# A change to a kernel

A Trainium2 kernel in raw Bass for eight cores. Each change is traced through the code before it is run; then its result is given, and at the end why.

## The inputs

From the reference program:

~~~python
kernel_name = 'mk_prb_d1_jaxref_1024_f81179'
def setup_inputs(seed: int = 0):
    np.random.seed(seed)
    _w = jnp.asarray
    def _L0_attn_setup():
        import jax, jax.numpy as jnp
        import numpy as np
        H = 16
        EPS = 1e-12
        def _l2norm(t):
            n = jnp.sqrt(jnp.sum(t * t, axis=-1, keepdims=True))
            return t / jnp.maximum(n, EPS)
        key = jax.random.key(seed)
        ks = jax.random.split(key, 7)
        B, L, D = (2, 2048, 1024)
        s = 0.02
        return {'x': jax.random.normal(ks[0], (B, L, D), dtype=jnp.float32), 'Wq': jax.random.normal(ks[1], (D, D), dtype=jnp.float32) * s, 'Wk': jax.random.normal(ks[2], (D, D), dtype=jnp.float32) * s, 'Wv': jax.random.normal(ks[3], (D, D), dtype=jnp.float32) * s, 'Wo': jax.random.normal(ks[4], (D, D), dtype=jnp.float32) * s, 'Wb': jax.random.normal(ks[5], (D, H), dtype=jnp.float32) * s, 'bb': jnp.zeros((H,), dtype=jnp.float32)}
    _L0_attn_in = _L0_attn_setup()
    def _L0_ffn_setup():
        import jax, jax.numpy as jnp
        import numpy as np
        MAX_VAL = 100.0
        key = jax.random.key(seed)
        k1, k2, k3 = jax.random.split(key, 3)
        B, S, D_IN, D_OUT = (4, 8192, 1024, 1024)
        x = jax.random.normal(k1, (B, S, D_IN), dtype=jnp.float32)
        weights = jax.random.normal(k2, (D_OUT, D_IN), dtype=jnp.float32)
        scale = jnp.ones((D_OUT,), dtype=jnp.float32)
        bias = jax.random.normal(k3, (D_OUT,), dtype=jnp.float32)
        return {'x': x, 'weights': weights, 'scale': scale, 'bias': bias}
    _L0_ffn_in = _L0_ffn_setup()
    _d = {
        "L0_attn_x": _L0_attn_in["x"],
        "L0_attn_Wq": _L0_attn_in["Wq"],
        "L0_attn_Wk": _L0_attn_in["Wk"],
        "L0_attn_Wv": _L0_attn_in["Wv"],
        "L0_attn_Wo": _L0_attn_in["Wo"],
        "L0_attn_Wb": _L0_attn_in["Wb"],
        "L0_attn_bb": _L0_attn_in["bb"],
        "L0_ffn_weights": _L0_ffn_in["weights"],
        "L0_ffn_scale": _L0_ffn_in["scale"],
        "L0_ffn_bias": _L0_ffn_in["bias"],
    }
    _x0 = _d["L0_attn_x"]
    _d["L0_attn_x"] = jax.random.normal(jax.random.fold_in(jax.random.key(seed), 1), (16, 2048, 1024), dtype=_x0.dtype)
    del _x0
    return _d
~~~

## The kernel

This version passes the check below. Parts that the changes do not touch are left out, as marked.

~~~python
import numpy as np
import concourse.bass as bass
import concourse.mybir as mybir
from concourse.bass_utils import run_bass_kernel_spmd
F32 = mybir.dt.float32
BF16 = mybir.dt.bfloat16
AF = mybir.ActivationFunctionType
ALU = mybir.AluOpType
AX = mybir.AxisListType
D = 1024
H = 16
DH = 64
NT = D // 128
PAIRS = H // 2
TL = 128
LN_EPS = 1e-5
L2_EPS = 1e-12
CLIP = 100.0
LEAD = 4
XS = 4
XNS = 2
XTS = 5
KS = 5
QS = 4
OS = 6
CS = 2
def mixed(t):
    if t <= LEAD:
        return []
    if t < LEAD + 4:
        u = t - LEAD - 1
        return [2 * u, 2 * u + 1]
    return [t - 2]
def bank_tables(ntl):
    number, bank_of, before, latest = {}, {}, {}, {}
    def add(key, bank, name, count):
        number[key] = len(number)
        bank_of[key] = bank
        before[key] = latest.get(bank)
        latest[bank] = (name, count)
    def first(kind, name, t):
        for j in range(2):
            add((kind, t, j), 2 * t + j, name, 2 * t + j + 1)
    rot = [0]
    def turn(key, name, count):
        add(key, rot[0] % 7, name, count)
        rot[0] += 1
    def pair(kind, name, t):
        for j in range(2):
            turn((kind, t, j), name, 2 * t + j + 1)
    add(("x", 0), 4, "x_turned", 1)
    add(("x", 1), 5, "x_turned", 2)
    add(("f", 0), 4, "scale_ev", 1)
    add(("f", 1), 5, "scale_ev", 2)
# ... lines 55 to 69 left out
    def score(t):
        for i in range(4):
            turn(("s", t, i), "masked", 4 * t + i + 1)
    def context(t):
        for half in range(2):
            turn(("c", t, half), "ctx_ev", 2 * t + half + 1)
    last = ntl - 1
    turn(("b", LEAD), "z_done", 2)
    pair("k", "kh_done", LEAD)
    pair("q", "qh_done", LEAD)
    turn(("v", LEAD, 0), "v_ev", 2 * LEAD + 1)
    turn(("b", LEAD + 1), "z_done", 3)
    turn(("v", LEAD, 1), "v_ev", 2 * LEAD + 2)
    score(0)
    pair("y", "y_ev", LEAD)
    for t in range(LEAD + 1, last):
        a = mixed(t)[-1]
        early = t < LEAD + 4
        s = a if early else t - 1
        score(s)
        context(s - 1)
        pair("k", "kh_done", t)
        pair("q", "qh_done", t)
        turn(("b", t + 1), "z_done", t + 1 - LEAD + 2)
        if early:
            pair("w", "w_add", s - 1)
        pair("v", "v_ev", t)
# ... lines 97 to 100 left out
        pair("w", "w_add", a)
    score(last - 1)
    context(last - 2)
    pair("k", "kh_done", last)
    pair("q", "qh_done", last)
    pair("v", "v_ev", last)
    pair("w", "w_add", last - 2)
# ... lines 108 to 116 left out
def build_program(NB=2, L=2048):
    CH = L // TL
    NTL = NB * CH
    LAST = NTL - 1
    nc = bass.Bass("TRN2", target_bir_lowering=False)
    x_hbm = nc.dram_tensor("x", [NB * L, D], F32, kind="ExternalInput").ap()
    wq_hbm = nc.dram_tensor("wq", [D, D], F32, kind="ExternalInput").ap()
    wk_hbm = nc.dram_tensor("wk", [D, D], F32, kind="ExternalInput").ap()
    wv_hbm = nc.dram_tensor("wv", [D, D], F32, kind="ExternalInput").ap()
    wo_hbm = nc.dram_tensor("wo", [D, D], F32, kind="ExternalInput").ap()
    wb_hbm = nc.dram_tensor("wb", [128, NT * H], F32, kind="ExternalInput").ap()
    bb_hbm = nc.dram_tensor("bb", [1, H], F32, kind="ExternalInput").ap()
    wfT_hbm = nc.dram_tensor("wfT", [D, D], F32, kind="ExternalInput").ap()
    fsc_hbm = nc.dram_tensor("fsc", [1, D], F32, kind="ExternalInput").ap()
    fbi_hbm = nc.dram_tensor("fbi", [1, D], F32, kind="ExternalInput").ap()
    out_hbm = nc.dram_tensor("out", [NB * L, D], F32, kind="ExternalOutput").ap()
    Wq = nc.alloc_sbuf_tensor("Wq", [128, NT * D], BF16)
    Wk = nc.alloc_sbuf_tensor("Wk", [128, NT * D], BF16)
    Wv = nc.alloc_sbuf_tensor("Wv", [128, NT * D], BF16)
    Wo = nc.alloc_sbuf_tensor("Wo", [128, NT * D], BF16)
    Wf = nc.alloc_sbuf_tensor("Wf", [128, NT * D], BF16)
    Wb = nc.alloc_sbuf_tensor("Wb", [128, NT * H], BF16)
    bb = nc.alloc_sbuf_tensor("bb_all", [128, H], F32)
    bias = nc.alloc_sbuf_tensor("bias_all", [128, D], F32)
    scale = nc.alloc_sbuf_tensor("scale_all", [128, D], BF16)
    ident = nc.alloc_sbuf_tensor("ident", [128, TL], BF16)
    mask = nc.alloc_sbuf_tensor("mask", [128, TL], BF16)
    iota = nc.alloc_sbuf_tensor("iota", [128, TL], F32)
    eps = nc.alloc_sbuf_tensor("eps", [128, 1], F32)
    xf = nc.alloc_sbuf_tensor("xf", [128, XS * D], F32)
    xn = nc.alloc_sbuf_tensor("xn", [128, XNS * D], BF16)
    xnT = nc.alloc_sbuf_tensor("xnT", [128, XTS * D], BF16)
    kh = nc.alloc_sbuf_tensor("kh", [128, KS * D], BF16)
    kT = nc.alloc_sbuf_tensor("kT", [128, KS * D], BF16)
    qh = nc.alloc_sbuf_tensor("qh", [128, QS * D], BF16)
    qT = nc.alloc_sbuf_tensor("qT", [128, KS * D], BF16)
    vt = nc.alloc_sbuf_tensor("vt", [128, KS * D], BF16)
    sT = nc.alloc_sbuf_tensor("sT", [128, 2 * D], BF16)
    ctxT = nc.alloc_sbuf_tensor("ctxT", [128, CS * D], BF16)
    Sb = nc.alloc_sbuf_tensor("Sb", [128, 2 * 512], BF16)
    outt = nc.alloc_sbuf_tensor("outt", [128, OS * D], F32)
    sq = nc.alloc_sbuf_tensor("sq", [128, 2 * 512], F32)
    bn = nc.alloc_sbuf_tensor("bn", [128, 12], F32)
    mv = nc.alloc_sbuf_tensor("mv", [128, 4 * 2], F32)
    lnv = nc.alloc_sbuf_tensor("lnv", [128, 4], F32)
    rstd = nc.alloc_sbuf_tensor("rstd", [128, 4], F32)
    nmr = nc.alloc_sbuf_tensor("nmr", [128, 4], F32)
    zb = nc.alloc_sbuf_tensor("zb", [128, LEAD * H], F32)
    ez = nc.alloc_sbuf_tensor("ez", [128, LEAD * H], F32)
    lz = nc.alloc_sbuf_tensor("lz", [128, LEAD * H], F32)
    beta = nc.alloc_sbuf_tensor("beta", [128, LEAD * H], F32)
    ssk = nc.alloc_sbuf_tensor("ssk", [128, 2 * H], F32)
    lnk = nc.alloc_sbuf_tensor("lnk", [128, 2 * H], F32)
    rk = nc.alloc_sbuf_tensor("rk", [128, 2 * H], F32)
    fk = nc.alloc_sbuf_tensor("fk", [128, 2 * H], F32)
    ssq = nc.alloc_sbuf_tensor("ssq", [128, 2 * H], F32)
    lnq = nc.alloc_sbuf_tensor("lnq", [128, 2 * H], F32)
    rq = nc.alloc_sbuf_tensor("rq", [128, 2 * H], F32)
    pS = nc.alloc_psum_tensor("pS", [128, 512], F32)
    pB = [nc.alloc_psum_tensor(f"pB{i}", [128, 512], F32) for i in range(7)]
    banks = [p[:, :] for p in pB] + [pS[:, :]]
    fill, bank_of, before = bank_tables(NTL)
    def new_sem(name):
        return nc.alloc_semaphore(name=name)
# ... lines 181 to 184 left out
    wk_landed = [new_sem(f"wk_landed{i}") for i in range(NT)]
    wq_landed = [new_sem(f"wq_landed{i}") for i in range(NT)]
    wv_landed = [new_sem(f"wv_landed{i}") for i in range(NT)]
    wo_landed = [new_sem(f"wo_landed{i}") for i in range(NT)]
    wf_landed = [new_sem(f"wf_landed{i}") for i in range(NT)]
    wb_landed = new_sem("wb_landed")
    bb_landed = new_sem("bb_landed")
    bias_row_landed = new_sem("bias_row_landed")
    scale_row_landed = new_sem("scale_row_landed")
    bias_parts = new_sem("bias_parts")
    x_added = [new_sem(f"x_added{i}") for i in range(OS)]
    stored = [new_sem(f"stored{i}") for i in range(OS)]
    bank_full = new_sem("bank_full")
# ... lines 198 to 206 left out
    guard_k = new_sem("guard_k")
# ... lines 208 to 217 left out
    sq_done = new_sem("sq_done")
# ... lines 219 to 221 left out
    frees = {n: new_sem(n) for n in ("x_turned", "z_done", "kh_done", "qh_done", "v_ev", "y_ev", "w_add", "scale_ev", "bias_ev",
                                      "masked", "ctx_ev")}
# ... lines 224 to 227 left out
    def slot(buf, t, n, c0=0, c1=D):
        return buf[:, (t % n) * D + c0:(t % n) * D + c1]
    def turns(t, n, first=0):
        return 16 * len(range(first + (t - first) % n, t + 1, n))
    def bank(key):
        return banks[bank_of[key]]
    def beta_count(t):
        return 1 if t < LEAD else t - LEAD + 2
    def last_in_batch(t):
        return t % CH == CH - 1
    def pe_program(pe):
        def claim(key):
            if before[key] is not None:
                name, count = before[key]
                pe.wait_ge(frees[name], count)
            return bank(key)
        def xnT_ready(t):
            if t < LEAD:
                pe.wait_ge(frees["x_turned"], t + 1)
            else:
                pe.wait_ge(xnT_landed[t % XTS], turns(t, XTS, LEAD))
        def turn_x(t):
            pe.wait_ge(affine, t + 1)
            dst = bank(("x", t)).bitcast(BF16)
            for i in range(NT):
                ins = pe.transpose(dst[:, i * 128:i * 128 + 128], slot(xn, t, XNS, i * 128, i * 128 + 128),
                                   ident[:, :])
            ins.then_inc(bank_full, 1)
        def slices(kind, W, tiles, there=None):
# ... lines 257 to 271 left out
        def spread_scale():
            pe.wait_ge(ident_done, 2)
            pe.wait_ge(scale_row_landed, 16)
            for j in range(2):
                pe.matmul(claim(("f", j)), ones_row, scale_row[:, j * 512:j * 512 + 512],
                          start=True, stop=True).then_inc(bank_full, 1)
        def spread_bias(j):
            pe.wait_ge(bias_parts, 5)
            b = claim(("g", j))
            for i in range(3):
                ins = pe.matmul(b, ones_row, bias_row[i][:, j * 512:j * 512 + 512], start=(i == 0), stop=(i == 2))
            ins.then_inc(bank_full, 1)
        def value_slice(di):
            if di == 3:
                spread_scale()
            if di >= 4 and di - 2 < LEAD:
                turn_x(di - 2)
            if di >= 6:
                spread_bias(di - 6)
            pe.wait_ge(wv_landed[di], 16)
        def ffn_slice(di):
            pe.wait_ge(sign_done, di + 1)
        def key_slice(di):
            pe.wait_ge(wk_landed[di], 16)
        def first_keys():
            for lo, hi in ((0, 5), (5, NT)):
                for t in range(2):
                    for di in range(lo, hi):
                        if t == 0:
                            key_slice(di)
                        for j in range(2):
                            key = ("k", t, j)
                            if di == 0:
                                claim(key)
                            ins = pe.matmul(bank(key), slot(xnT, t, XTS, di * 128, di * 128 + 128),
                                            Wk[:, di * D + j * 512:di * D + j * 512 + 512],
                                            start=(di == 0), stop=(di == NT - 1))
                            if di == NT - 1:
                                ins.then_inc(bank_full, 1)
        def query_slice(di):
            pe.wait_ge(wq_landed[di], 16)
        def first_betas():
            b = claim(("b", 0))
            pe.wait_ge(wb_landed, 16)
            for t in range(LEAD):
                for di in range(NT):
                    ins = pe.matmul(b[:, t * H:(t + 1) * H], slot(xnT, t, XTS, di * 128, di * 128 + 128),
                                    Wb[:, di * H:(di + 1) * H], start=(di == 0), stop=(di == NT - 1))
            ins.then_inc(bank_full, 1)
        def beta_logits(t):
            b = claim(("b", t))
            xnT_ready(t)
            for di in range(NT):
                ins = pe.matmul(b[:, 0:H], slot(xnT, t, XTS, di * 128, di * 128 + 128),
                                Wb[:, di * H:(di + 1) * H], start=(di == 0), stop=(di == NT - 1))
            ins.then_inc(bank_full, 1)
        def project(kind, W, t, j, ahead=None, at=2):
            b = claim((kind, t, j))
            for di in range(NT):
                if di == at and ahead is not None:
                    group_ready(*ahead)
                if di == 6 and ahead is not None:
                    queries_turned(ahead[0])
                ins = pe.matmul(b, slot(xnT, t, XTS, di * 128, di * 128 + 128),
                                W[:, di * D + j * 512:di * D + j * 512 + 512],
                                start=(di == 0), stop=(di == NT - 1))
            ins.then_inc(bank_full, 1)
        def mix_half(t, j, ahead=None):
            b = claim(("w", t, j))
            for c in range(PAIRS):
                p = 2 * (c % 4) + c // 4
                if c == 2 and ahead is not None:
                    group_ready(*ahead)
                if c == 6 and ahead is not None:
                    queries_turned(ahead[0])
                if j == 0 and c % 4 == 0:
                    pe.wait_ge(frees["ctx_ev"], 2 * t + c // 4 + 1)
                if t == 0 and j == 0:
                    pe.wait_ge(wo_landed[p], 16)
                ins = pe.matmul(b, slot(ctxT, t, CS, c * 128, c * 128 + 128),
                                Wo[:, p * D + j * 512:p * D + j * 512 + 512],
                                start=(c == 0), stop=(c == PAIRS - 1))
            ins.then_inc(bank_full, 1)
        def mix(t, ahead=None):
            mix_half(t, 0)
            mix_half(t, 1, ahead)
# ... lines 358 to 371 left out
        def queries_turned(s):
            if s is not None:
                pe.wait_ge(qT_landed[s % KS], turns(s, KS))
        def scores(t):
            for half in range(2):
                into = [bank(("s", t, 2 * half)), bank(("s", t, 2 * half + 1))]
                for i in range(4):
                    c0 = (t % KS) * D + (4 * half + i) * 128
                    for h01 in range(2):
                        rows = slice(64 * h01, 64 * h01 + 64)
                        for k01 in range(2):
                            ins = pe.matmul(into[h01][64 * k01:64 * k01 + 64, i * 128:(i + 1) * 128],
                                            kT[rows, c0 + 64 * k01:c0 + 64 * k01 + 64], qT[rows, c0:c0 + 128],
                                            start=True, stop=True)
                        if i == 3:
                            ins.then_inc(bank_full, 1)
        def context(t):
            first = t % CH == 0
            into = [bank(("c", t, 0)), claim(("c", t, 1))]
            if not first:
                for i in range(4):
                    for half in range(2):
                        p = 2 * i + half
                        for h01 in range(2):
                            head = slice(64 * h01, 64 * h01 + 64)
                            rows = slice(64 * (h01 ^ half), 64 * (h01 ^ half) + 64)
                            s0 = ((t - 1) % 2) * 512 + p * 64
                            c0 = (t % KS) * D + p * 128
                            pe.matmul(into[half][rows, i * 128:(i + 1) * 128], Sb[head, s0:s0 + 64],
                                      qT[head, c0:c0 + 128], start=(i == 0), stop=True, skip_group_check=True)
            for half in range(2):
                for i in range(4):
                    p = 2 * i + half
                    for h01 in range(2):
                        rows = slice(64 * (h01 ^ half), 64 * (h01 ^ half) + 64)
                        v0 = (t % KS) * D + p * 128 + 64 * h01
                        s0 = (p // 4) * D + h01 * 512 + (p % 4) * 128
                        ins = pe.matmul(into[half][rows, i * 128:(i + 1) * 128], vt[:, v0:v0 + 64],
                                        sT[:, s0:s0 + 128], start=(first and i == 0), stop=True, skip_group_check=True)
                ins.then_inc(bank_full, 1)
            if last_in_batch(t):
                return
            for p in range(PAIRS):
                for h01 in range(2):
                    rows = slice(64 * h01, 64 * h01 + 64)
                    c0 = (t % KS) * D + p * 128 + 64 * h01
                    ins = pe.matmul(pS[rows, 64 * p:64 * p + 64], kh[:, c0:c0 + 64], vt[:, c0:c0 + 64],
                                    start=False, stop=True, skip_group_check=True)
            ins.then_inc(state_full, 1)
# ... lines 421 to 439 left out
            project("q", Wq, t, 0)
            project("q", Wq, t, 1)
        t = LEAD
        beta_logits(t)
        project("k", Wk, t, 0)
        project("k", Wk, t, 1)
        project("q", Wq, t, 0)
        project("q", Wq, t, 1)
        project("v", Wv, t, 0)
        beta_logits(t + 1)
        project("v", Wv, t, 1, (0, None), at=6)
        scores(0)
        project("y", Wf, t, 0)
        project("y", Wf, t, 1, (1, 0))
        for t in range(LEAD + 1, LEAD + 4):
            u, a = mixed(t)
            scores(a)
            context(u)
            project("k", Wk, t, 0)
            project("k", Wk, t, 1)
            project("q", Wq, t, 0)
            project("q", Wq, t, 1)
            beta_logits(t + 1)
            mix(u)
            project("v", Wv, t, 0)
            project("v", Wv, t, 1, (a + 1, a))
# ... lines 466 to 470 left out
        for t in range(LEAD + 4, LAST):
            scores(t - 1)
            context(t - 2)
            project("k", Wk, t, 0)
            project("k", Wk, t, 1)
            project("q", Wq, t, 0)
            project("q", Wq, t, 1)
            beta_logits(t + 1)
            project("v", Wv, t, 0)
            project("v", Wv, t, 1)
            project("y", Wf, t, 0)
            project("y", Wf, t, 1)
            mix(t - 2, (t, t - 1))
        scores(LAST - 1)
        context(LAST - 2)
        project("k", Wk, LAST, 0)
        project("k", Wk, LAST, 1)
        project("q", Wq, LAST, 0)
        project("q", Wq, LAST, 1)
        project("v", Wv, LAST, 0)
# ... lines 491 to 500 left out
    def act_program(act):
        steps = [0]
        def settle(ins):
            steps[0] += 1
            ins.then_inc(act_step, 1)
            act.wait_ge(act_step, steps[0])
        def rstd_of(t):
            c = t % 4
            act.wait_ge(stats_done, t + 1)
            settle(act.activation(lnv[:, c:c + 1], mv[:, 2 * c + 1:2 * c + 2], AF.Ln, bias=eps[:, :]))
            act.activation(rstd[:, c:c + 1], lnv[:, c:c + 1], AF.Exp, scale=-0.5).then_inc(rstd_done, 1)
        def normalise(t):
            c = t % 4
            act.wait_ge(nmr_done, t - LEAD + 1)
            u = t - XNS
            if u < LEAD:
                act.wait_ge(bank_full, fill[("x", u)] + 1)
            else:
                act.wait_ge(xnT_landed[u % XTS], turns(u, XTS, LEAD))
            act.activation(slot(xn, t, XNS), slot(xf, t, XS), AF.Identity,
                           bias=nmr[:, c:c + 1], scale=rstd[:, c:c + 1]).then_inc(affine, 1)
        def xnT_evac(t):
            act.wait_ge(bank_full, fill[("x", t)] + 1)
            act.copy(slot(xnT, t, XTS), bank(("x", t)).bitcast(BF16)).then_inc(frees["x_turned"], 1)
        def beta_of(t, c0, c1):
            act.wait_ge(frees["z_done"], beta_count(t))
            settle(act.activation(ez[:, c0:c1], zb[:, c0:c1], AF.Exp, scale=-1.0))
            settle(act.activation(lz[:, c0:c1], ez[:, c0:c1], AF.Ln, bias=1.0))
            act.activation(beta[:, c0:c1], lz[:, c0:c1], AF.Exp, scale=-1.0).then_inc(beta_done, 1)
        def square(key, n):
            act.wait_ge(bank_full, fill[key] + 1)
            if n >= 2:
                act.wait_ge(sum_done, n - 1)
            act.activation(sq[:, (n % 2) * 512:(n % 2 + 1) * 512], bank(key), AF.Square).then_inc(sq_done, 1)
        def rk_of(t):
            c = slice((t % 2) * H, (t % 2 + 1) * H)
            act.wait_ge(guard_k, t + 1)
            settle(act.activation(lnk[:, c], ssk[:, c], AF.Ln))
            act.activation(rk[:, c], lnk[:, c], AF.Exp, scale=-0.5).then_inc(rk_done, 1)
        def rq_of(t):
            c = slice((t % 2) * H, (t % 2 + 1) * H)
            act.wait_ge(guard_q, t + 1)
            settle(act.activation(lnq[:, c], ssq[:, c], AF.Ln))
            act.activation(rq[:, c], lnq[:, c], AF.Exp, scale=-0.5).then_inc(rq_done, 1)
        def v_evac(t, j):
            key = ("v", t, j)
            act.wait_ge(bank_full, fill[key] + 1)
            act.copy(slot(vt, t, KS, j * 512, j * 512 + 512), bank(key)).then_inc(frees["v_ev"], 1)
        def ctx_evac(t, half):
            key = ("c", t, half)
            act.wait_ge(bank_full, fill[key] + 1)
            act.copy(slot(ctxT, t, CS, half * 512, half * 512 + 512), bank(key)).then_inc(frees["ctx_ev"], 1)
        def spad_evac(t):
            if last_in_batch(t):
                return
            act.wait_ge(state_full, t - t // CH + 1)
            act.copy(Sb[:, (t % 2) * 512:(t % 2 + 1) * 512], pS[:, :]).then_inc(spad_ev, 1)
# ... lines 558 to 587 left out
            n += 2
            rq_of(t)
        t = LEAD
        square(("k", t, 0), n)
        square(("k", t, 1), n + 1)
        beta_of(t, (t % LEAD) * H, (t % LEAD + 1) * H)
        rk_of(t)
        square(("q", t, 0), n + 2)
        square(("q", t, 1), n + 3)
        n += 4
        rq_of(t)
        v_evac(t, 0)
        v_evac(t, 1)
        beta_of(t + 1, ((t + 1) % LEAD) * H, ((t + 1) % LEAD + 1) * H)
        rstd_of(t + 2)
        normalise(t + 2)
        for t in range(LEAD + 1, NTL):
            u = mixed(t)[0]
            ctx_evac(u, 0)
            ctx_evac(u, 1)
            spad_evac(u)
            square(("k", t, 0), n)
            square(("k", t, 1), n + 1)
            rk_of(t)
            square(("q", t, 0), n + 2)
            square(("q", t, 1), n + 3)
            n += 4
            rq_of(t)
            v_evac(t, 0)
            v_evac(t, 1)
            if t + 1 < NTL:
                beta_of(t + 1, ((t + 1) % LEAD) * H, ((t + 1) % LEAD + 1) * H)
            if t + 2 < NTL:
                rstd_of(t + 2)
                normalise(t + 2)
# ... lines 623 to 630 left out
    def dve_program(v):
        def stats(t):
            c = t % 4
            v.wait_ge(x_landed[t % XS], turns(t, XS))
            if t > 0:
                v.wait_ge(stats_done, t)
            v.bn_stats(bn[:, 0:6], slot(xf, t, XS, 0, 512))
            v.bn_stats(bn[:, 6:12], slot(xf, t, XS, 512, 1024)).then_inc(bn_done, 1)
            v.wait_ge(bn_done, t + 1)
            v.bn_aggr(mv[:, 2 * c:2 * c + 2], bn[:, :]).then_inc(stats_done, 1)
        def shift(t):
            c = t % 4
            v.wait_ge(rstd_done, t + 1)
            v.wait_ge(stats_done, t + 1)
            v.tensor_scalar(nmr[:, c:c + 1], mv[:, 2 * c:2 * c + 1], -1.0, rstd[:, c:c + 1],
                            ALU.mult, ALU.mult).then_inc(nmr_done, 1)
        def first_affine(t):
            v.wait_ge(rstd_done, t + 1)
            v.wait_ge(stats_done, t + 1)
            if t >= XNS:
                v.wait_ge(bank_full, fill[("x", t - XNS)] + 1)
            v.tensor_scalar(slot(xn, t, XNS), slot(xf, t, XS), mv[:, 2 * t:2 * t + 1], rstd[:, t:t + 1],
                            ALU.subtract, ALU.mult).then_inc(affine, 1)
        def first_logits():
            v.wait_ge(bb_landed, 16)
            v.wait_ge(bank_full, fill[("b", 0)] + 1)
            v.tensor_tensor(zb[:, :].rearrange("p (a c) -> p a c", c=H),
                            bank(("b", 0))[:, 0:LEAD * H].rearrange("p (a c) -> p a c", c=H),
                            bb[:, :].unsqueeze(1).broadcast_to([128, LEAD, H]), ALU.add).then_inc(frees["z_done"], 1)
        def logits(t):
            key = ("b", t)
            c = slice((t % LEAD) * H, (t % LEAD + 1) * H)
            v.wait_ge(bank_full, fill[key] + 1)
            v.wait_ge(beta_done, beta_count(t) - 1)
            v.tensor_tensor(zb[:, c], bank(key)[:, 0:H], bb[:, :], ALU.add).then_inc(frees["z_done"], 1)
        def head_sums(ss, t, n, j):
            c0 = (t % 2) * H + j * 8
            v.wait_ge(sq_done, n + 1)
            v.tensor_reduce(ss[:, c0:c0 + 8],
                            sq[:, (n % 2) * 512:(n % 2 + 1) * 512].rearrange("p (a c) -> p a c", c=DH),
                            AX.X, ALU.add).then_inc(sum_done, 1)
        def guard(ss, t, n, sem):
            c = slice((t % 2) * H, (t % 2 + 1) * H)
            v.wait_ge(sum_done, n)
            v.tensor_scalar(ss[:, c], ss[:, c], L2_EPS * L2_EPS, None, ALU.max).then_inc(sem, 1)
        def scaled(dst, key, by, name):
            c0 = (key[1] % 2) * H + key[2] * 8
            src = bank(key).rearrange("p (a c) -> p a c", c=DH)
            v.tensor_tensor(dst.rearrange("p (a c) -> p a c", c=DH), src,
                            by[:, c0:c0 + 8].unsqueeze(2).broadcast_to([128, 8, DH]),
                            ALU.mult).then_inc(frees[name], 1)
        def key_factor(t):
            c = slice((t % 2) * H, (t % 2 + 1) * H)
            v.wait_ge(rk_done, t + 1)
            v.wait_ge(beta_done, beta_count(t))
            v.tensor_tensor(fk[:, c], rk[:, c], beta[:, (t % LEAD) * H:(t % LEAD + 1) * H],
                            ALU.mult).then_inc(fk_done, 1)
        def keys_half(t, j):
            if t >= KS:
                v.wait_ge(kT_landed[t % KS], turns(t - KS, KS))
                v.wait_ge(state_full, t - KS - (t - KS) // CH + (0 if last_in_batch(t - KS) else 1))
            v.wait_ge(fk_done, t + 1)
            scaled(slot(kh, t, KS, j * 512, j * 512 + 512), ("k", t, j), fk, "kh_done")
        def queries_half(t, j):
            v.wait_ge(rq_done, t + 1)
            if t >= QS:
                u = t - QS
                v.wait_ge(qT_landed[u % KS], turns(u, KS))
            scaled(slot(qh, t, QS, j * 512, j * 512 + 512), ("q", t, j), rq, "qh_done")
        def keys(t):
            keys_half(t, 0)
            keys_half(t, 1)
        def queries(t):
            queries_half(t, 0)
            queries_half(t, 1)
        def mask_scores(t):
            for i in range(4):
                key = ("s", t, i)
                v.wait_ge(bank_full, fill[key] + 1)
                if i == 0 and t > 0:
                    v.wait_ge(bank_full, fill[("c", t - 1, 1)] + 1)
                v.tensor_tensor(sT[:, i * 512:(i + 1) * 512].rearrange("p (a c) -> p a c", c=TL),
                                bank(key).rearrange("p (a c) -> p a c", c=TL),
                                mask[:, :].unsqueeze(1).broadcast_to([128, 4, TL]),
                                ALU.mult).then_inc(frees["masked"], 1)
        def ffn(t, j):
            key = ("y", t, j)
            o = slot(outt, t, OS, j * 512, j * 512 + 512)
            if j == 0 and t >= OS:
                v.wait_ge(stored[t % OS], turns(t - OS, OS))
            v.wait_ge(bank_full, fill[key] + 1)
            v.tensor_tensor(o, bank(key), bias[:, j * 512:j * 512 + 512], ALU.add).then_inc(frees["y_ev"], 1)
        def clip(t):
            v.wait_ge(frees["y_ev"], 2 * t + 2)
            v.tensor_scalar(slot(outt, t, OS), slot(outt, t, OS), CLIP, -CLIP, ALU.min, ALU.max).then_inc(clipped, 1)
        def mix(t):
            for j in range(2):
                key = ("w", t, j)
                o = slot(outt, t, OS, j * 512, j * 512 + 512)
                v.wait_ge(bank_full, fill[key] + 1)
                if j == 0:
                    v.wait_ge(clipped, t + 1)
                    if t >= LAST - 1:
                        v.wait_ge(x_in, t - LAST + 2)
                v.tensor_tensor(o, o, bank(key), ALU.add).then_inc(frees["w_add"], 1)
        def add_x(t):
            v.wait_ge(clipped, t + 1)
            v.tensor_tensor(slot(outt, t, OS), slot(outt, t, OS), slot(xf, t, XS), ALU.add).then_inc(x_in, 1)
        def bias_part(i):
            if i > 0:
                v.wait_ge(bias_parts, 2 * i)
            v.tensor_copy(bias_row[i], bias_rest).then_inc(bias_parts, 1)
            if i < 2:
                v.wait_ge(bias_parts, 2 * i + 1)
                v.tensor_tensor(bias_rest, bias_rest, bias_row[i], ALU.subtract).then_inc(bias_parts, 1)
        def sign(i):
            w = Wf[:, i * D:(i + 1) * D]
            v.wait_ge(wf_landed[i], 16)
            v.tensor_scalar(w, slot(outt, i, OS), 0.0, 0.5, ALU.is_ge, ALU.subtract).then_inc(compared, 1)
            v.wait_ge(compared, i + 1)
            v.tensor_tensor(w, w, scale[:, :], ALU.mult).then_inc(sign_done, 1)
# ... lines 752 to 808 left out
            queries_half(t, 0)
        queries_half(LEAD - 1, 1)
        t = LEAD
        logits(t)
        head_sums(ssk, t, n, 0)
        head_sums(ssk, t, n + 1, 1)
        guard(ssk, t, n + 2, guard_k)
        v.wait_ge(frees["qh_done"], 2 * LEAD)
        v.memset(pS[:, :], 0.0).then_inc(state_zero, 1)
        key_factor(t)
        keys_half(t, 0)
        head_sums(ssq, t, n + 2, 0)
        head_sums(ssq, t, n + 3, 1)
        n += 4
        guard(ssq, t, n, guard_q)
        keys_half(t, 1)
        queries(t)
        logits(t + 1)
        mask_scores(0)
        ffn(t, 0)
        stats(t + 2)
# ... lines 830 to 832 left out
        for t in range(LEAD + 1, NTL):
            u = mixed(t)[0]
            mask_scores(u + 1)
            if last_in_batch(u):
                v.wait_ge(bank_full, fill[("c", u, 1)] + 1)
                v.memset(pS[:, :], 0.0).then_inc(state_zero, 1)
            head_sums(ssk, t, n, 0)
            head_sums(ssk, t, n + 1, 1)
            guard(ssk, t, n + 2, guard_k)
            head_sums(ssq, t, n + 2, 0)
            key_factor(t)
            keys_half(t, 0)
            head_sums(ssq, t, n + 3, 1)
            n += 4
            guard(ssq, t, n, guard_q)
            keys_half(t, 1)
            queries(t)
            if t == LAST:
                break
            logits(t + 1)
            if t < LEAD + 4:
                mix(u)
            if t + 2 < NTL:
# ... lines 856 to 877 left out
    def pool_program(pool):
        pool.iota(iota[:, :], [[1, TL]], base=0, channel_multiplier=-1,
                  allow_small_or_imprecise_dtypes=True).then_inc(iota_done, 1)
        for i in range(NT):
            pool.dma_start(Wv[:, i * D:(i + 1) * D], wv_hbm[i * 128:(i + 1) * 128, :]).then_inc(wv_landed[i], 16)
            if i == 0:
                pool.dma_start(scale_row, fsc_hbm).then_inc(scale_row_landed, 16)
        for i in range(NT):
            if i >= OS:
                pool.wait_ge(compared, i - OS + 1)
            pool.dma_start(slot(outt, i, OS), wfT_hbm[i * 128:(i + 1) * 128, :]).then_inc(wf_landed[i], 16)
            if i == 0:
                pool.dma_start(Wb[:, :], wb_hbm).then_inc(wb_landed, 16)
        for W, hbm, landed in ((Wk, wk_hbm, wk_landed), (Wq, wq_hbm, wq_landed)):
            for i in range(NT):
                pool.dma_start(W[:, i * D:(i + 1) * D], hbm[i * 128:(i + 1) * 128, :]).then_inc(landed[i], 16)
        pool.wait_ge(qT_landed[0], 16)
        for i in range(NT):
            pool.dma_start(Wo[:, i * D:(i + 1) * D], wo_hbm[i * 128:(i + 1) * 128, :]).then_inc(wo_landed[i], 16)
        for t in range(LAST - 1):
            pool.wait_ge(frees["w_add"], 2 * t + 2)
            pool.dma_start(slot(outt, t, OS), x_hbm[t * TL:(t + 1) * TL, :],
                           accum_op=ALU.add).then_inc(x_added[t % OS], 16)
    def sp_program(sp):
        def load(t):
            if t >= XS:
                sp.wait_ge(affine, t - XS + 1)
            sp.dma_start(slot(xf, t, XS), x_hbm[t * TL:(t + 1) * TL, :]).then_inc(x_landed[t % XS], 16)
        def turn_x(t):
            sp.wait_ge(affine, t + 1)
            if t >= XTS:
                u = t - XTS
                last = ("q", u, 1) if u < LEAD else ("y", u, 1)
                sp.wait_ge(bank_full, fill[last] + 1)
            sp.dma_start_transpose(slot(xnT, t, XTS).rearrange("p (a c) -> p a c", c=TL),
                                   slot(xn, t, XNS)).then_inc(xnT_landed[t % XTS], 16)
        def turn_k(t):
            sp.wait_ge(frees["kh_done"], 2 * t + 2)
            if t >= KS:
                sp.wait_ge(bank_full, fill[("s", t - KS, 3)] + 1)
            sp.dma_start_transpose(slot(kT, t, KS).rearrange("p (a c) -> p a c", c=TL),
                                   slot(kh, t, KS)).then_inc(kT_landed[t % KS], 16)
        def turn_q(t):
            sp.wait_ge(frees["qh_done"], 2 * t + 2)
            if t >= KS:
                sp.wait_ge(bank_full, fill[("c", t - KS, 1)] + 1)
            sp.dma_start_transpose(slot(qT, t, KS).rearrange("p (a c) -> p a c", c=TL),
                                   slot(qh, t, QS)).then_inc(qT_landed[t % KS], 16)
        def store(t):
            sp.wait_ge(x_added[t % OS], turns(t, OS))
            sp.dma_start(out_hbm[t * TL:(t + 1) * TL, :], slot(outt, t, OS)).then_inc(stored[t % OS], 16)
# ... lines 929 to 975 left out
def swap_heads(w):
    return np.ascontiguousarray(w.reshape(PAIRS // 2, 2, 2, DH, D)[:, [[0, 0], [1, 1]], [[0, 1], [1, 0]]].reshape(D, D))
def beta_blocks(w):
    return np.ascontiguousarray(w.reshape(NT, 128, H).transpose(1, 0, 2).reshape(128, NT * H))
def host_layout(m):
    m = dict(m)
    m["wb"] = beta_blocks(m["wb"])
    m["wo"] = swap_heads(m["wo"])
    m["x"] = np.ascontiguousarray(m["x"].reshape(-1, D))
    m["wfT"] = np.ascontiguousarray(m.pop("wf").T)
    return m
def kernel(L0_attn_x, L0_attn_Wq, L0_attn_Wk, L0_attn_Wv, L0_attn_Wo,
           L0_attn_Wb, L0_attn_bb, L0_ffn_weights, L0_ffn_scale, L0_ffn_bias):
    B, L, D_ = L0_attn_x.shape
# ... lines 990 to 999 left out
        bb=np.ascontiguousarray(np.asarray(L0_attn_bb, dtype=np.float32).reshape(1, H)),
# ... lines 1001 to 1012 left out
~~~

## The check

Each version is built for the chip and then run in the instruction-level simulator with its race detector on. The run must end, and the outputs must be finite and agree with the reference within bounds. A version can fail by a data race, a semaphore race, a deadlock, NaN or inf, wrong values, a read of memory that it has not written, or a refusal by the build. The simulator fills memory that was never written with NaN and refuses most reads of bytes that still belong to an earlier tile.

## Change 1, to the kernel above

~~~diff
--- before.py
+++ after.py
@@ -24,6 +24,14 @@
 QS = 4
 OS = 6
 CS = 2
+KW = D + H
+KEY_HEADS = ((10, 16), (0, 5), (5, 10))
+def heads(kind, t, j):
+    if kind == "k" and t >= LEAD:
+        return KEY_HEADS[j]
+    return 8 * j, 8 * j + 8
+def keys_count(t):
+    return 2 * (min(t, LEAD - 1) + 1) + 3 * max(0, t - LEAD + 1)
 def mixed(t):
     if t <= LEAD:
         return []
@@ -48,6 +56,9 @@
     def pair(kind, name, t):
         for j in range(2):
             turn((kind, t, j), name, 2 * t + j + 1)
+    def key_banks(t):
+        for j in range(3):
+            turn(("k", t, j), "kh_done", keys_count(t) - 2 + j)
     add(("x", 0), 4, "x_turned", 1)
     add(("x", 1), 5, "x_turned", 2)
     add(("f", 0), 4, "scale_ev", 1)
@@ -74,12 +85,9 @@
         for half in range(2):
             turn(("c", t, half), "ctx_ev", 2 * t + half + 1)
     last = ntl - 1
-    turn(("b", LEAD), "z_done", 2)
-    pair("k", "kh_done", LEAD)
+    key_banks(LEAD)
     pair("q", "qh_done", LEAD)
-    turn(("v", LEAD, 0), "v_ev", 2 * LEAD + 1)
-    turn(("b", LEAD + 1), "z_done", 3)
-    turn(("v", LEAD, 1), "v_ev", 2 * LEAD + 2)
+    pair("v", "v_ev", LEAD)
     score(0)
     pair("y", "y_ev", LEAD)
     for t in range(LEAD + 1, last):
@@ -88,9 +96,8 @@
         s = a if early else t - 1
         score(s)
         context(s - 1)
-        pair("k", "kh_done", t)
+        key_banks(t)
         pair("q", "qh_done", t)
-        turn(("b", t + 1), "z_done", t + 1 - LEAD + 2)
         if early:
             pair("w", "w_add", s - 1)
         pair("v", "v_ev", t)
@@ -101,7 +108,7 @@
         pair("w", "w_add", a)
     score(last - 1)
     context(last - 2)
-    pair("k", "kh_done", last)
+    key_banks(last)
     pair("q", "qh_done", last)
     pair("v", "v_ev", last)
     pair("w", "w_add", last - 2)
@@ -131,7 +138,7 @@
     fbi_hbm = nc.dram_tensor("fbi", [1, D], F32, kind="ExternalInput").ap()
     out_hbm = nc.dram_tensor("out", [NB * L, D], F32, kind="ExternalOutput").ap()
     Wq = nc.alloc_sbuf_tensor("Wq", [128, NT * D], BF16)
-    Wk = nc.alloc_sbuf_tensor("Wk", [128, NT * D], BF16)
+    Wk = nc.alloc_sbuf_tensor("Wk", [128, NT * KW], BF16)
     Wv = nc.alloc_sbuf_tensor("Wv", [128, NT * D], BF16)
     Wo = nc.alloc_sbuf_tensor("Wo", [128, NT * D], BF16)
     Wf = nc.alloc_sbuf_tensor("Wf", [128, NT * D], BF16)
@@ -188,6 +195,7 @@
     wo_landed = [new_sem(f"wo_landed{i}") for i in range(NT)]
     wf_landed = [new_sem(f"wf_landed{i}") for i in range(NT)]
     wb_landed = new_sem("wb_landed")
+    wb_placed = new_sem("wb_placed")
     bb_landed = new_sem("bb_landed")
     bias_row_landed = new_sem("bias_row_landed")
     scale_row_landed = new_sem("scale_row_landed")
@@ -304,7 +312,7 @@
                             if di == 0:
                                 claim(key)
                             ins = pe.matmul(bank(key), slot(xnT, t, XTS, di * 128, di * 128 + 128),
-                                            Wk[:, di * D + j * 512:di * D + j * 512 + 512],
+                                            Wk[:, di * KW + j * 512:di * KW + j * 512 + 512],
                                             start=(di == 0), stop=(di == NT - 1))
                             if di == NT - 1:
                                 ins.then_inc(bank_full, 1)
@@ -318,14 +326,21 @@
                     ins = pe.matmul(b[:, t * H:(t + 1) * H], slot(xnT, t, XTS, di * 128, di * 128 + 128),
                                     Wb[:, di * H:(di + 1) * H], start=(di == 0), stop=(di == NT - 1))
             ins.then_inc(bank_full, 1)
-        def beta_logits(t):
-            b = claim(("b", t))
-            xnT_ready(t)
-            for di in range(NT):
-                ins = pe.matmul(b[:, 0:H], slot(xnT, t, XTS, di * 128, di * 128 + 128),
-                                Wb[:, di * H:(di + 1) * H], start=(di == 0), stop=(di == NT - 1))
-            ins.then_inc(bank_full, 1)
+        def keys_with_beta(t):
+            if t == LEAD:
+                pe.wait_ge(wb_placed, 1)
+            for j in range(3):
+                b = claim(("k", t, j))
+                if j == 0:
+                    xnT_ready(t)
+                c0 = KEY_HEADS[j][0] * DH
+                c1 = KEY_HEADS[j][1] * DH if j > 0 else KW
+                for di in range(NT):
+                    ins = pe.matmul(b[:, 0:c1 - c0], slot(xnT, t, XTS, di * 128, di * 128 + 128),
+                                    Wk[:, di * KW + c0:di * KW + c1], start=(di == 0), stop=(di == NT - 1))
+                ins.then_inc(bank_full, 1)
         def project(kind, W, t, j, ahead=None, at=2):
+            stride = KW if kind == "k" else D
             b = claim((kind, t, j))
             for di in range(NT):
                 if di == at and ahead is not None:
@@ -333,7 +348,7 @@
                 if di == 6 and ahead is not None:
                     queries_turned(ahead[0])
                 ins = pe.matmul(b, slot(xnT, t, XTS, di * 128, di * 128 + 128),
-                                W[:, di * D + j * 512:di * D + j * 512 + 512],
+                                W[:, di * stride + j * 512:di * stride + j * 512 + 512],
                                 start=(di == 0), stop=(di == NT - 1))
             ins.then_inc(bank_full, 1)
         def mix_half(t, j, ahead=None):
@@ -440,13 +455,10 @@
             project("q", Wq, t, 0)
             project("q", Wq, t, 1)
         t = LEAD
-        beta_logits(t)
-        project("k", Wk, t, 0)
-        project("k", Wk, t, 1)
+        keys_with_beta(t)
         project("q", Wq, t, 0)
         project("q", Wq, t, 1)
         project("v", Wv, t, 0)
-        beta_logits(t + 1)
         project("v", Wv, t, 1, (0, None), at=6)
         scores(0)
         project("y", Wf, t, 0)
@@ -455,11 +467,9 @@
             u, a = mixed(t)
             scores(a)
             context(u)
-            project("k", Wk, t, 0)
-            project("k", Wk, t, 1)
+            keys_with_beta(t)
             project("q", Wq, t, 0)
             project("q", Wq, t, 1)
-            beta_logits(t + 1)
             mix(u)
             project("v", Wv, t, 0)
             project("v", Wv, t, 1, (a + 1, a))
@@ -471,11 +481,9 @@
         for t in range(LEAD + 4, LAST):
             scores(t - 1)
             context(t - 2)
-            project("k", Wk, t, 0)
-            project("k", Wk, t, 1)
+            keys_with_beta(t)
             project("q", Wq, t, 0)
             project("q", Wq, t, 1)
-            beta_logits(t + 1)
             project("v", Wv, t, 0)
             project("v", Wv, t, 1)
             project("y", Wf, t, 0)
@@ -483,8 +491,7 @@
             mix(t - 2, (t, t - 1))
         scores(LAST - 1)
         context(LAST - 2)
-        project("k", Wk, LAST, 0)
-        project("k", Wk, LAST, 1)
+        keys_with_beta(LAST)
         project("q", Wq, LAST, 0)
         project("q", Wq, LAST, 1)
         project("v", Wv, LAST, 0)
@@ -531,7 +538,9 @@
             act.wait_ge(bank_full, fill[key] + 1)
             if n >= 2:
                 act.wait_ge(sum_done, n - 1)
-            act.activation(sq[:, (n % 2) * 512:(n % 2 + 1) * 512], bank(key), AF.Square).then_inc(sq_done, 1)
+            h0, h1 = heads(*key)
+            w = (h1 - h0) * DH
+            act.activation(sq[:, (n % 2) * 512:(n % 2) * 512 + w], bank(key)[:, 0:w], AF.Square).then_inc(sq_done, 1)
         def rk_of(t):
             c = slice((t % 2) * H, (t % 2 + 1) * H)
             act.wait_ge(guard_k, t + 1)
@@ -591,14 +600,14 @@
         square(("k", t, 0), n)
         square(("k", t, 1), n + 1)
         beta_of(t, (t % LEAD) * H, (t % LEAD + 1) * H)
+        square(("k", t, 2), n + 2)
         rk_of(t)
-        square(("q", t, 0), n + 2)
-        square(("q", t, 1), n + 3)
-        n += 4
+        square(("q", t, 0), n + 3)
+        square(("q", t, 1), n + 4)
+        n += 5
         rq_of(t)
         v_evac(t, 0)
         v_evac(t, 1)
-        beta_of(t + 1, ((t + 1) % LEAD) * H, ((t + 1) % LEAD + 1) * H)
         rstd_of(t + 2)
         normalise(t + 2)
         for t in range(LEAD + 1, NTL):
@@ -608,15 +617,15 @@
             spad_evac(u)
             square(("k", t, 0), n)
             square(("k", t, 1), n + 1)
+            beta_of(t, (t % LEAD) * H, (t % LEAD + 1) * H)
+            square(("k", t, 2), n + 2)
             rk_of(t)
-            square(("q", t, 0), n + 2)
-            square(("q", t, 1), n + 3)
-            n += 4
+            square(("q", t, 0), n + 3)
+            square(("q", t, 1), n + 4)
+            n += 5
             rq_of(t)
             v_evac(t, 0)
             v_evac(t, 1)
-            if t + 1 < NTL:
-                beta_of(t + 1, ((t + 1) % LEAD) * H, ((t + 1) % LEAD + 1) * H)
             if t + 2 < NTL:
                 rstd_of(t + 2)
                 normalise(t + 2)
@@ -657,27 +666,30 @@
             v.tensor_tensor(zb[:, :].rearrange("p (a c) -> p a c", c=H),
                             bank(("b", 0))[:, 0:LEAD * H].rearrange("p (a c) -> p a c", c=H),
                             bb[:, :].unsqueeze(1).broadcast_to([128, LEAD, H]), ALU.add).then_inc(frees["z_done"], 1)
-        def logits(t):
-            key = ("b", t)
+        def logits(t, n):
+            key = ("k", t, 0)
             c = slice((t % LEAD) * H, (t % LEAD + 1) * H)
-            v.wait_ge(bank_full, fill[key] + 1)
+            w = (KEY_HEADS[0][1] - KEY_HEADS[0][0]) * DH
+            v.wait_ge(sq_done, n + 1)
             v.wait_ge(beta_done, beta_count(t) - 1)
-            v.tensor_tensor(zb[:, c], bank(key)[:, 0:H], bb[:, :], ALU.add).then_inc(frees["z_done"], 1)
+            v.tensor_tensor(zb[:, c], bank(key)[:, w:w + H], bb[:, :], ALU.add).then_inc(frees["z_done"], 1)
         def head_sums(ss, t, n, j):
-            c0 = (t % 2) * H + j * 8
+            h0, h1 = heads("k" if ss is ssk else "q", t, j)
+            c0 = (t % 2) * H + h0
             v.wait_ge(sq_done, n + 1)
-            v.tensor_reduce(ss[:, c0:c0 + 8],
-                            sq[:, (n % 2) * 512:(n % 2 + 1) * 512].rearrange("p (a c) -> p a c", c=DH),
+            v.tensor_reduce(ss[:, c0:c0 + h1 - h0],
+                            sq[:, (n % 2) * 512:(n % 2) * 512 + (h1 - h0) * DH].rearrange("p (a c) -> p a c", c=DH),
                             AX.X, ALU.add).then_inc(sum_done, 1)
         def guard(ss, t, n, sem):
             c = slice((t % 2) * H, (t % 2 + 1) * H)
             v.wait_ge(sum_done, n)
             v.tensor_scalar(ss[:, c], ss[:, c], L2_EPS * L2_EPS, None, ALU.max).then_inc(sem, 1)
         def scaled(dst, key, by, name):
-            c0 = (key[1] % 2) * H + key[2] * 8
-            src = bank(key).rearrange("p (a c) -> p a c", c=DH)
+            h0, h1 = heads(*key)
+            c0 = (key[1] % 2) * H + h0
+            src = bank(key)[:, 0:(h1 - h0) * DH].rearrange("p (a c) -> p a c", c=DH)
             v.tensor_tensor(dst.rearrange("p (a c) -> p a c", c=DH), src,
-                            by[:, c0:c0 + 8].unsqueeze(2).broadcast_to([128, 8, DH]),
+                            by[:, c0:c0 + h1 - h0].unsqueeze(2).broadcast_to([128, h1 - h0, DH]),
                             ALU.mult).then_inc(frees[name], 1)
         def key_factor(t):
             c = slice((t % 2) * H, (t % 2 + 1) * H)
@@ -690,16 +702,14 @@
                 v.wait_ge(kT_landed[t % KS], turns(t - KS, KS))
                 v.wait_ge(state_full, t - KS - (t - KS) // CH + (0 if last_in_batch(t - KS) else 1))
             v.wait_ge(fk_done, t + 1)
-            scaled(slot(kh, t, KS, j * 512, j * 512 + 512), ("k", t, j), fk, "kh_done")
+            h0, h1 = heads("k", t, j)
+            scaled(slot(kh, t, KS, h0 * DH, h1 * DH), ("k", t, j), fk, "kh_done")
         def queries_half(t, j):
             v.wait_ge(rq_done, t + 1)
             if t >= QS:
                 u = t - QS
                 v.wait_ge(qT_landed[u % KS], turns(u, KS))
             scaled(slot(qh, t, QS, j * 512, j * 512 + 512), ("q", t, j), rq, "qh_done")
-        def keys(t):
-            keys_half(t, 0)
-            keys_half(t, 1)
         def queries(t):
             queries_half(t, 0)
             queries_half(t, 1)
@@ -809,21 +819,22 @@
             queries_half(t, 0)
         queries_half(LEAD - 1, 1)
         t = LEAD
-        logits(t)
+        logits(t, n)
         head_sums(ssk, t, n, 0)
         head_sums(ssk, t, n + 1, 1)
-        guard(ssk, t, n + 2, guard_k)
+        head_sums(ssk, t, n + 2, 2)
+        guard(ssk, t, n + 3, guard_k)
         v.wait_ge(frees["qh_done"], 2 * LEAD)
         v.memset(pS[:, :], 0.0).then_inc(state_zero, 1)
         key_factor(t)
         keys_half(t, 0)
-        head_sums(ssq, t, n + 2, 0)
-        head_sums(ssq, t, n + 3, 1)
-        n += 4
+        keys_half(t, 1)
+        head_sums(ssq, t, n + 3, 0)
+        head_sums(ssq, t, n + 4, 1)
+        n += 5
         guard(ssq, t, n, guard_q)
-        keys_half(t, 1)
+        keys_half(t, 2)
         queries(t)
-        logits(t + 1)
         mask_scores(0)
         ffn(t, 0)
         stats(t + 2)
@@ -836,20 +847,22 @@
             if last_in_batch(u):
                 v.wait_ge(bank_full, fill[("c", u, 1)] + 1)
                 v.memset(pS[:, :], 0.0).then_inc(state_zero, 1)
+            logits(t, n)
             head_sums(ssk, t, n, 0)
             head_sums(ssk, t, n + 1, 1)
-            guard(ssk, t, n + 2, guard_k)
-            head_sums(ssq, t, n + 2, 0)
+            head_sums(ssk, t, n + 2, 2)
+            guard(ssk, t, n + 3, guard_k)
+            head_sums(ssq, t, n + 3, 0)
             key_factor(t)
             keys_half(t, 0)
-            head_sums(ssq, t, n + 3, 1)
-            n += 4
+            keys_half(t, 1)
+            head_sums(ssq, t, n + 4, 1)
+            n += 5
             guard(ssq, t, n, guard_q)
-            keys_half(t, 1)
+            keys_half(t, 2)
             queries(t)
             if t == LAST:
                 break
-            logits(t + 1)
             if t < LEAD + 4:
                 mix(u)
             if t + 2 < NTL:
@@ -888,9 +901,13 @@
             pool.dma_start(slot(outt, i, OS), wfT_hbm[i * 128:(i + 1) * 128, :]).then_inc(wf_landed[i], 16)
             if i == 0:
                 pool.dma_start(Wb[:, :], wb_hbm).then_inc(wb_landed, 16)
-        for W, hbm, landed in ((Wk, wk_hbm, wk_landed), (Wq, wq_hbm, wq_landed)):
+        for W, hbm, landed, stride in ((Wk, wk_hbm, wk_landed, KW), (Wq, wq_hbm, wq_landed, D)):
             for i in range(NT):
-                pool.dma_start(W[:, i * D:(i + 1) * D], hbm[i * 128:(i + 1) * 128, :]).then_inc(landed[i], 16)
+                pool.dma_start(W[:, i * stride:i * stride + D],
+                               hbm[i * 128:(i + 1) * 128, :]).then_inc(landed[i], 16)
+        pool.wait_ge(wb_landed, 16)
+        pool.tensor_copy(Wk[:, :].rearrange("p (a c) -> p a c", c=KW)[:, :, D:KW],
+                         Wb[:, :].rearrange("p (a c) -> p a c", c=H)).then_inc(wb_placed, 1)
         pool.wait_ge(qT_landed[0], 16)
         for i in range(NT):
             pool.dma_start(Wo[:, i * D:(i + 1) * D], wo_hbm[i * 128:(i + 1) * 128, :]).then_inc(wo_landed[i], 16)
@@ -912,7 +929,7 @@
             sp.dma_start_transpose(slot(xnT, t, XTS).rearrange("p (a c) -> p a c", c=TL),
                                    slot(xn, t, XNS)).then_inc(xnT_landed[t % XTS], 16)
         def turn_k(t):
-            sp.wait_ge(frees["kh_done"], 2 * t + 2)
+            sp.wait_ge(frees["kh_done"], keys_count(t))
             if t >= KS:
                 sp.wait_ge(bank_full, fill[("s", t - KS, 3)] + 1)
             sp.dma_start_transpose(slot(kT, t, KS).rearrange("p (a c) -> p a c", c=TL),
~~~

### Trace

1. The diff in order.
   - New constants: `KW` = 1040, `KEY_HEADS`, `heads`, `keys_count`.
   - `bank_tables`: tiles from `LEAD` on get three key banks; the "b" banks after ("b", 0) go.
   - `Wk` is 8×1040 wide; new semaphore `wb_placed`.
   - PE: `first_keys` and `project` use stride `KW`; `beta_logits` becomes part of `keys_with_beta`.
   - ACT: `square` has variable width, three key squares per tile, `beta_of(t)` within tile t, `n += 5`.
   - DVE: `logits` reads key bank 0; `head_sums`, `scaled`, `keys_half` take head ranges; `keys` is removed.
   - Pool: strided `Wk` loads and a `tensor_copy` of `Wb` into `Wk`.
   - SP: `turn_k` waits `keys_count(t)`.

2. SBUF space. Per partition the printed buffers are: five weights 81920 (now 82176), `Wb` 256, `bb` 64, `bias` 4096, `scale` 2048, `ident`, `mask`, `iota`, `eps` 1028, `xf` 16384, `xn` 4096, `xnT`, `kh`, `kT`, `qT`, `vt` 51200, `qh` 8192, `sT` and `ctxT` 8192, `Sb` 2048, `outt` 24576, `sq` 4096, LayerNorm smalls 128, beta buffers 1024, norm buffers 896. The sum is 210244 before and 210500 after. The Trainium skill's SBUF page gives about 208 KiB usable, so about 2300 remain. `bias_row` and its like are defined in unseen lines; the growth itself is 256 bytes.

3. New columns of `Wk`. Do they have a writer before the first read? Loads write `W[:, i * stride:i * stride + D]`, so bytes of columns 0..1023 of each 1040 block. The copy writes `[:, :, D:KW]`, columns 1024..1039, from `Wb` after `pool.wait_ge(wb_landed, 16)`, and raises `wb_placed`. The PE runs `pe.wait_ge(wb_placed, 1)` at t = 4. Copy and loads are disjoint, and both operands are BF16 in SBUF, legal for GpSimd. `first_keys` reads `di * KW + j * 512`, at most column 1023. `slices` is left out; whether it ever takes `Wk` cannot be read here.

4. Matmul shapes. j = 0: c0 = 640, c1 = 1040, 400 columns, keys of heads 10..15 in 0..383 and logits in 384..399. j = 1: 0..319. j = 2: 320..639. All are within one 512-column bank, each with its own `start` and `stop`. `logits` reads `bank(key)[:, w:w + H]` with w = 384. The value is found where it was written.

5. Table order against PE order, since `bank_full` is one counter. At t = 4 the table has k×3, q×2, v×2, s×4, y×2; the PE runs `keys_with_beta`, q, q, v, v, `scores(0)`, y, y. Early tiles: s, c, k×3, q, then `pair("w", "w_add", s - 1)`, v; the PE has `mix(u)` after q and before v. Steady and last agree likewise in the printed parts. Each k matmul group increments once, three per tile.

6. Rotation. Can a claim wait on something later? At t = 4 the banks are k 0,1,2; q 3,4; v 5,6; s 0,1,2,3; y 4,5. So s(0) follows k0, k1, k2, q0, all freed by DVE work that needs only earlier PE output. `group_ready` is left out; the table gives it these holders. At t = 5, s(1) sits in 6,0,1,2 after v1 and s(0); c(0) in 3,4 after s(0,3) and y0; k in 5,6,0 after y1, s, s.
   A steady tile still uses 17 turns: s 0–3, c 4,5, k 6–8, q 9,10, v 11,12, y 13,14, w 15,16. k0 follows the previous w1; k1, k2, q0, q1 follow s0..s3; y0, y1, w0 follow k0, k1, k2; w1 follows q0. The next s0 follows q1 where it used to follow b. `queries(t)` on the DVE precedes its steady-tile `ffn` and `mix`, and needs nothing past q1, so no cycle appears. In the last tile one more k shifts later places by one; their order on the PE is unchanged in the printed lines.

7. `kh_done` counts. Tiles 0..3 give 8. `keys_count(4)` = 8 + 3 = 11, table counts 9, 10, 11. `keys_count(5)` = 14. The DVE runs `keys_half(t, 0)`, 1, 2 in that order, so count 9 means bank k0 is read. `turn_k` waits 11 at t = 4. All three halves are covered.

8. Two readers of bank k0: ACT `square` and DVE `logits`. Would they collide, both reading one PSUM bank? The Trainium skill's PSUM page makes even read against read an error. `logits(t, n)` waits `sq_done` ≥ n + 1, raised by the completed square of k0. ACT then squares k1, another bank. `scaled` on k0 comes after `fk_done`, which follows `rk_done`, hence all three squares. The bank is refilled only after `kh_done`; `logits` is before it through `z_done`, `beta_done`, `key_factor`, `fk_done`. Ordered on both sides.

9. Cycle of ACT and DVE inside a tile. ACT: squares n, n+1, `beta_of`, n+2, `rk_of`, n+3, n+4, `rq_of`. DVE: `logits` (needs square n and the previous `beta_done`), sums n, n+1, n+2, `guard` at n + 3, sum n+3, keys 0 and 1, sum n+4, guard at n + 5, key 2, queries. Square n+2 waits `sum_done` ≥ n + 1, which is sum n. `beta_of` needs `logits`, first in that chain. Sum n+2 needs square n+2, which needs no later sum. At t = 4 the DVE does key halves 0 and 1 before sum n+3; `rk_of` precedes those squares on ACT. For `beta_count`: t = 4 asks `beta_done` 1 and `z_done` 2; t = 5 asks 2 and 3; LAST asks LAST − 3 and LAST − 2. `logits(t, n)` now runs before the `if t == LAST: break`, so the last tile has its increment.

10. Slots of `sq` with five per tile. Slot is n % 2 on both engines; square m waits sums up to m − 2, the last reader of that half. Widths 384, 320, 320, 512, 512 match in `square` and `head_sums` through the same `heads`. `ssk` heads 10..15, 0..4, 5..9 cover all 16 before `guard`. `kh` columns 640..1023, 0..319, 320..639 cover the slot.

11. Removed waits. `beta_logits(t + 1)` held `xnT_ready`, which covered the later k, q, v, y of that tile. Now `if j == 0: xnT_ready(t)` stands before the first k matmul, with `turns(4, XTS, LEAD)` = 16. `turn_x` overwrites the slot of u ≥ LEAD after ("y", u, 1), still its last reader. The `zb` slot of t − 4 was read before `beta_done` ≥ `beta_count(t)` − 1; the `beta` slot was read by `key_factor(t - 4)`, behind `fk_done` on the DVE before `logits(t)`.

12. Removed helper `keys`. No printed line calls it; the `LEAD` loop is partly unseen and cannot be judged.

13. Weighing. No fault was met in the printed lines. The riskiest new access is the DVE read of logits in bank k0 beside ACT's square, and `v.wait_ge(sq_done, n + 1)` closes it. Remaining doubt lies in unseen lines: `slices`, `group_ready`, a call of `keys`. The forecast is that the version passes.

Verdict before the run: it passes the check (chance of passing: 87 in 100).

### Result

The version passed the check. It also gave the right result on a Trainium2 chip.

## Why change 1 passed

A near version failed with a data race:

~~~text
PsumBankConflict: PSUM bank conflict (core 0): Activation READ(pB2) and the earlier DVE READ(pB2) both use PSUM bank 3, partitions 0-31, and nothing orders them: the earlier instruction is DVE instruction #110 and engine Activation is only synchronized with DVE instructions through #108.
Prior Instruction I-6483 : DVE TensorTensor out=[dt.float32@zb_set:[[64, 128], [1, 16]]] in=[dt.float32@pB2_set+384:[[512, 128], [1, 16]], dt.float32@bb_all_set:[[16, 128], [1, 16]]] op=AluOpType.add  update:S[z_done]++1
[cut]
~~~

From that version to this one:

~~~diff
--- before.py
+++ after.py
@@ -26,5 +26,5 @@
 CS = 2
 KW = D + H
-KEY_HEADS = ((0, 5), (5, 10), (10, 16))
+KEY_HEADS = ((10, 16), (0, 5), (5, 10))
 def heads(kind, t, j):
     if kind == "k" and t >= LEAD:
@@ -335,5 +335,5 @@
                     xnT_ready(t)
                 c0 = KEY_HEADS[j][0] * DH
-                c1 = KEY_HEADS[j][1] * DH if j < 2 else KW
+                c1 = KEY_HEADS[j][1] * DH if j > 0 else KW
                 for di in range(NT):
                     ins = pe.matmul(b[:, 0:c1 - c0], slot(xnT, t, XTS, di * 128, di * 128 + 128),
@@ -598,7 +598,8 @@
             rq_of(t)
         t = LEAD
-        for j in range(3):
-            square(("k", t, j), n + j)
+        square(("k", t, 0), n)
+        square(("k", t, 1), n + 1)
         beta_of(t, (t % LEAD) * H, (t % LEAD + 1) * H)
+        square(("k", t, 2), n + 2)
         rk_of(t)
         square(("q", t, 0), n + 3)
@@ -615,7 +616,8 @@
             ctx_evac(u, 1)
             spad_evac(u)
-            for j in range(3):
-                square(("k", t, j), n + j)
+            square(("k", t, 0), n)
+            square(("k", t, 1), n + 1)
             beta_of(t, (t % LEAD) * H, (t % LEAD + 1) * H)
+            square(("k", t, 2), n + 2)
             rk_of(t)
             square(("q", t, 0), n + 3)
@@ -665,9 +667,9 @@
                             bank(("b", 0))[:, 0:LEAD * H].rearrange("p (a c) -> p a c", c=H),
                             bb[:, :].unsqueeze(1).broadcast_to([128, LEAD, H]), ALU.add).then_inc(frees["z_done"], 1)
-        def logits(t):
-            key = ("k", t, 2)
+        def logits(t, n):
+            key = ("k", t, 0)
             c = slice((t % LEAD) * H, (t % LEAD + 1) * H)
-            w = (KEY_HEADS[2][1] - KEY_HEADS[2][0]) * DH
-            v.wait_ge(bank_full, fill[key] + 1)
+            w = (KEY_HEADS[0][1] - KEY_HEADS[0][0]) * DH
+            v.wait_ge(sq_done, n + 1)
             v.wait_ge(beta_done, beta_count(t) - 1)
             v.tensor_tensor(zb[:, c], bank(key)[:, w:w + H], bb[:, :], ALU.add).then_inc(frees["z_done"], 1)
@@ -818,7 +820,7 @@
         queries_half(LEAD - 1, 1)
         t = LEAD
+        logits(t, n)
         head_sums(ssk, t, n, 0)
         head_sums(ssk, t, n + 1, 1)
-        logits(t)
         head_sums(ssk, t, n + 2, 2)
         guard(ssk, t, n + 3, guard_k)
@@ -846,7 +848,7 @@
                 v.wait_ge(bank_full, fill[("c", u, 1)] + 1)
                 v.memset(pS[:, :], 0.0).then_inc(state_zero, 1)
+            logits(t, n)
             head_sums(ssk, t, n, 0)
             head_sums(ssk, t, n + 1, 1)
-            logits(t)
             head_sums(ssk, t, n + 2, 2)
             guard(ssk, t, n + 3, guard_k)
~~~

The easiest place to break was bank k0 of each tile from `LEAD` on. It now holds keys of heads 10 to 15 in columns 0 to 383 and the logits in columns 384 to 399, so ACT's `square` and DVE's `logits` both read it. The Trainium skill's PSUM page says two engines on one bank and quadrant at once collide, read against read included, and the message reports a breach of that rule.

`v.wait_ge(sq_done, n + 1)` keeps it right: the DVE reads k0 only after ACT's square of k0 has completed. ACT's next square goes to k1, another bank. The later `scaled` on k0 stands behind `fk_done`.

The near version put the logits in `("k", t, 2)` and waited for `v.wait_ge(bank_full, fill[key] + 1)` and, by `beta_done`, for an earlier beta. The first shows the matmul is done, and neither says anything of ACT's square of that bank. Its message names DVE TensorTensor I-6483, reading pB2 at +384 into `zb`, and an Activation READ of pB2, the square of that key bank: as `square` number n + 2 it waits, of the DVE's work, only for `sum_done` of n + 1, which is `head_sums(ssk, t, n, 0)`, two DVE instructions before `logits`. ACT was synchronized with the DVE only through #108, and the read is #110.

In this version the logits sit in k0, so `logits` and the k2 square use different banks; `beta_of`, which waits for `logits` through `z_done`, also stands before that square.

The trace in hindsight. The forecast was right. Step 8 decided it: it asked whether two readers of k0 collide, took the read-against-read rule and closed it with `sq_done`; the near version's message confirms that rule. Recounted and correct: the 210244 and 210500 bytes, 17 turns per steady tile, the bank rotation at t = 4 and 5, `kh_done` 11 and 14, and the `beta_count` values. Steps 2, 3, 5, 6 and 12 leaned partly on left-out lines (`bias_row`, `slices`, the table's tail, `group_ready`, a call of `keys`); the pass settles those doubts for the simulator, and the separate chip run gave the right result.

To carry over. When a change puts a second result into a PSUM bank that another engine already reads, check that the two engines' reads are ordered against each other; a wait on the matmul that filled the bank does not order them.
